# A change to a kernel

A Trainium2 kernel in raw Bass. Each change is traced through the code before it is run; then its result is given, and at the end why.

## The inputs

From the reference program:

~~~python
kernel_name = 'mk_macaron_d1_jaxref_r4_67c260'
~~~

The reference program's inputs, by name, type and shape:

~~~text
L0_attn_x: float32 [8, 1024, 256]
L0_attn_ln_g: float32 [256]
L0_attn_ln_b: float32 [256]
L0_attn_h1_w1: float32 [256, 1024]
L0_attn_h1_b1: float32 [1024]
L0_attn_h1_w2: float32 [1024, 256]
L0_attn_h1_b2: float32 [256]
L0_attn_h2_w1: float32 [256, 1024]
L0_attn_h2_b1: float32 [1024]
L0_attn_h2_w2: float32 [1024, 256]
L0_attn_h2_b2: float32 [256]
L0_attn_fm_w1: float32 [256, 1024]
L0_attn_fm_b1: float32 [1024]
L0_attn_fm_w2: float32 [1024, 256]
L0_attn_fm_b2: float32 [256]
L0_ffn_rms_w: float32 [256]
L0_ffn_gate_w: float32 [64, 256]
L0_ffn_w13: float32 [64, 256, 256]
L0_ffn_w2: float32 [64, 128, 256]
L0_ffn_sw_gate: float32 [256, 128]
L0_ffn_sw_up: float32 [256, 128]
L0_ffn_sw_down: float32 [128, 256]
~~~

## The kernel

This version passes the check below. Parts that the changes do not touch are left out, as marked.

~~~python
from contextlib import ExitStack
import concourse.bass as bass
import numpy as np
from concourse import mybir
fp32 = mybir.dt.float32
bf16 = mybir.dt.bfloat16
u32 = mybir.dt.uint32
ALU = mybir.AluOpType
ACT = mybir.ActivationFunctionType
AX = mybir.AxisListType
ds = bass.ds
P = 128
D = 256
KD = D // P
SEQS, SEQ = 8, 1024
TOKENS = SEQS * SEQ
TILES = TOKENS // P
GT = 4
GROUPS = TILES // GT
GW = GT * P
# ... lines 21 to 26 stand in the diff
        self.eng, self.sem, self.passed = eng, sem, passed
        self.total, self.n, self.first = 0, 0, 0
    def enter(self, i, per):
        self.first, self.n, self.per = self.total + i * per, 0, per
    def leave(self, times):
        assert self.n == self.per, (self.n, self.per)
        self.total, self.n, self.first = self.total + times * self.per, 0, self.total + times * self.per
# ... lines 34 to 37 left out
    def settle(self):
        self.eng.wait_ge(self.sem, self.first + self.n)
    def settle_alone(self):
        hold(self.eng, self.sem, self.first + self.n, self.passed)
# ... lines 42 to 47 left out
def rows(ap, g, tiles=GT):
    v = ap.rearrange("(g t p) n -> g p t n", t=tiles, p=P)
    return v[ds(g, 1), :, :, :].rearrange("a p t n -> p (a t) n")
class Semaphores:
    def __init__(self, nc, outer):
        self.nc, self.outer = nc, outer
        self.free, self.taken, self.spent, self.late, self.made = [], [], [], [], 0
    def take(self, gathers, late):
# ... lines 56 to 60 left out
        if gathers:
            self.made += 1
            return self.outer.enter_context(self.nc.semaphore(f"gathers{self.made}"))
# ... lines 64 to 78 left out
        self.free, self.spent, self.late = self.free + self.spent, [], []
# ... lines 80 to 83 left out
class Kit:
    def __init__(self, nc, ctx, outer, tag):
        self.nc, self.ctx, self.outer, self.tag = nc, ctx, outer, tag
    def sb(self, name, shape, dt=fp32):
        return self.ctx.enter_context(self.nc.sbuf_tensor(f"{self.tag}_{name}", shape, dt))
    def ps(self, name, shape, dt=fp32):
        return self.ctx.enter_context(self.nc.psum_tensor(f"{self.tag}_{name}", shape, dt))
    def sem(self, name, gathers=False, late=False):
        return self.outer.take(gathers, late)
# ... lines 93 to 103 left out
        self.xg, self.w13, self.w2 = tiles("xg", [P, CH, D]), tiles("w13", [P, KD, 2 * INNER]), tiles("w2", [P, D])
# ... lines 105 to 110 left out
def dispatch(nc, outer, tag, consts, routing, x, w, xn_d, base_d, home, early):
    RX, RN, RB, F = 6, 4, 5, 2
    with ExitStack() as ctx:
        kit = Kit(nc, ctx, outer, tag)
        sb, ps, sem = kit.sb, kit.ps, kit.sem
# ... lines 116 to 120 left out
        xn = [sb(f"xn{s}", [P, GT, D]) for s in range(RN)]
        base = [sb(f"base{s}", [P, GT, D]) for s in range(RB)]
# ... lines 123 to 132 left out
        chosen = [sb(f"chosen{s}", [P, 2, GT, EXPERTS], bf16) for s in range(F)]
        either = [sb(f"either{s}", [P, GT, EXPERTS], bf16) for s in range(F)]
        before = [sb(f"before{s}", [P, GT, EXPERTS], bf16) for s in range(F)]
# ... lines 136 to 139 left out
        gap_all, late = sb("gap_all", [P, TILES]), sb("late", [P, 2, TILES])
# ... lines 141 to 143 left out
        ps_t = [ps(f"ps_t{k}", [P, GW]) for k in range(KD)]
# ... lines 145 to 205 left out
        def _(pool):
# ... lines 207 to 256 left out
            for e in range(early.GATHERED):
                for part in range(CH):
                    pool.indirect_dma_start(
                        out=early.xg[e][:, part, :], out_offset=None, in_=xn_d,
                        in_offset=bass.IndirectOffsetOnAxis(ap=routing["lists"][:, e, part:part + 1], axis=0),
# ... lines 262 to 495 left out
def experts(nc, outer, tag, consts, routing, w, xn_d, y_d, home, early):
    R, F, X = 4, 2, 3
    fr = mybir.dt.float32r
    with ExitStack() as ctx:
        kit = Kit(nc, ctx, outer, tag)
        sb, ps, sem = kit.sb, kit.ps, kit.sem
        w13, w2, xg = early.w13, early.w2, early.xg
# ... lines 503 to 508 left out
        ps_t = [ps(f"ps_t{s}", [P, KD, CAP]) for s in range(F)]
# ... lines 510 to 550 left out
        def _(pool):
            outer.next_stage(pool)
            for e in range(early.GATHERED, EXPERTS):
                if e >= R:
                    pool.wait_ge(turned, e - R + 1)
                for c in range(CH):
                    pool.indirect_dma_start(
                        out=xg[e % R][:, c, :], out_offset=None, in_=xn_d,
                        in_offset=bass.IndirectOffsetOnAxis(ap=routing["lists"][:, e, c:c + 1], axis=0),
# ... lines 560 to 684 left out
class Home:
# ... lines 686 to 688 left out
        sb, sem = self.kit.sb, self.kit.sem
        self.room = sb("room", [P, 6, self.ROOM])
# ... lines 691 to 696 left out
    def load(self, sp):
        w = self.w
        for n in range(6):
            name = ("h1", "h2", "fm")[n // 2] + ("_w1", "_w2")[n % 2]
            form, size = (("(k p) f -> p k f", KD), ("(c p) d -> p c d", 1024 // P))[n % 2]
            sp.dma_start(self.room[:, n, :].rearrange("p (a b) -> p a b", a=size), w[name].rearrange(form, p=P)).then_inc(self.loaded[n], 16)
# ... lines 703 to 716 left out
    def round(self, act, n):
        act.wait_ge(self.loaded[n], 16)
        act.activation(self.part(n, 0), self.room[:, n, :], ACT.Copy).then_inc(self.rounded, 1)
# ... lines 720 to 726 stand in the diff
    H1, H2, FM = range(3)
    PER = 3 * FC
    HALVES = GROUPS
# ... lines 730 to 772 left out
    with ExitStack() as ctx:
        kit = Kit(nc, ctx, outer, tag)
        sb, ps, sem = kit.sb, kit.ps, kit.sem
        w1, w2, b1, b2 = home.w1, home.w2, home.b1, home.b2
        g_row, b_row, b2_row = home.g_row, home.b_row, home.b2_row
        room = home.room[:, :, :].rearrange("p n a -> p (n a)")
        n_t = [sb(f"n_t_{part}", [P, KD, GW], fr) for part in "hl"]
        m_t = [sb(f"m_t_{part}", [P, KD, GW], fr) for part in "hl"]
        hid_pair = [sb(f"hid{s}", [P, 2, GW], fr) for s in range(PARTS)]
        hid = [[pair[:, part, :] for part in range(2)] for pair in hid_pair]
        over_hid = [nc.alloc_sbuf_tensor_at(f"final_total{11 + s}", [P, GT, D], fp32, offset=nc.sbuf_base - 2 * 4 * 2 * GW + s * 4 * 2 * GW) for s in range(2)]
        gelu = [sb(f"gelu{s}", [P, GW]) for s in range(GELUS)]
        proj = room[:, 4096:6144].rearrange("p (m k n) -> p m k n", m=2, k=KD)
        w2_rows = sb("w2_rows", [P, GT, D])
        scores = sb("scores", [P, 2, CW + P])
        state = [sb(f"state{s}", [P, KD, D]) for s in range(2)]
# ... lines 789 to 795 stand in the diff
        u_eps, u_r1, p_eps, p_r1 = [sb(f"small{k}", [P, GT]) for k in range(4)]
        x_under, x_root, o_under = [sb(f"{c}", [P, 2, GT]) for c in ("x_under", "x_root", "o_under")]
        x_r1, x_rr = x_root[:, 0, :], x_root[:, 1, :]
# ... lines 799 to 816 stand in the diff
        work = [ps(f"work{s}", [P, GW]) for s in range(2)]
        def split_up(flat, first, count, size, form, **sizes):
            return [flat[:, first + s * size:first + (s + 1) * size].rearrange(form, **sizes) for s in range(count)]
        def flat(tile, form):
            return tile[:, :, :].rearrange(form)
# ... lines 822 to 833 stand in the diff
        ps_y = [bank[:, :].rearrange("p (c d) -> p c d", c=CH) for bank in (acc[1], acc[2])]
        at = [home.weights_at]
        def over(name, shape):
            size = 4 * int(np.prod(shape[1:]))
            at[0] += size
            assert at[0] <= home.weights_at + 6 * 16384
            return nc.alloc_sbuf_tensor_at(f"final_{name}", shape, fp32, offset=at[0] - size)
        FR, FY, FF, FE, FS = 13, 4, 2, 4, 4
        sw_gate, sw_up, sw_down = over("sw_gate", [P, KD, INNER]), over("sw_up", [P, KD, INNER]), over("sw_down", [P, D])
        total = [over(f"total{s}", [P, GT, D]) for s in range(6)]
# ... lines 844 to 852 stand in the diff
        f_silu, f_hidden = [[over(f"{name}{s}", [P, GW]) for s in range(FF)] for name in ("silu", "hidden")]
        f_gate, f_up = [ring[0], ring[2]], [ring[1], acc[0]]
        f_down = [bank[:, :].rearrange("p (t d) -> p t d", t=2) for bank in (acc[1], acc[2])]
        def slot(g):
            return (g if g < FE else g - FE) % FF
        halves_due = [2] + [3 if i < 8 else 2 for i in range(GROUPS - FE - 1)]
# ... lines 859 to 864 left out
        def over_by(g):
            if g < FE:
# ... lines 867 to 877 stand in the diff
            return zn[:, j % 2, 0, :, :]
        def n_of(j):
            return zn[:, j % 2, 1, :, :]
        early_state, late_state = [t_rows[:, 2 * c:2 * c + 2, :] for c in range(2)]
# ... lines 882 to 885 left out
        base_loaded = [sem(f"base_loaded{s}") for s in range(XR)]
# ... lines 887 to 903 stand in the diff
        y_rows_loaded, out_stored = [sem(f"y_rows_loaded{s}") for s in range(FY)], [sem(f"out_stored{s}") for s in range(FS)]
        odds_ready, f_step, f_scaled, halved = sem("odds_ready", late=True), sem("f_step", late=True), sem("f_scaled", late=True), sem("halved", late=True)
        last_weighed = sem("last_weighed", late=True)
        f_normed, f_turned, xf_t_ready, sw_weighed = sem("f_normed", late=True), sem("f_turned", late=True), sem("xf_t_ready", late=True), sem("sw_weighed")
# ... lines 908 to 925 left out
        def scattered(sems, h):
            return sems[h % 2], 16 * 2 * GT * (h // 2 + 1)
# ... lines 928 to 934 left out
        def _(sp):
            FILLS = 16
            SPAN = SLOTS // FILLS // P
            def load_base(j):
                if j >= XR:
                    sp.wait_ge(x_stored[j % XR], 16 * (j // XR))
                sp.dma_start(x1_of(j), rows(base_d, j)).then_inc(base_loaded[j % XR], 16)
            def store(j):
# ... lines 943 to 958 stand in the diff
                if e >= WR:
# ... lines 960 to 964 left out
                sp.dma_start(e_w2[e % WR], w["w2"][e, :, :]).then_inc(e_w2_loaded[e % WR], 16)
# ... lines 966 to 971 stand in the diff
                if 2 <= j:
                    store(j - 2)
                    if j + 2 < HALVES:
# ... lines 975 to 981 stand in the diff
            sp.wait_ge(x_stored[(HALVES - 3) % XR], 16 * (HALVES // XR))
            def load_total(g):
                if g >= FR:
                    sp.wait_ge(out_stored[(g - FR) % FS], 16 * ((g - FR) // FS + 1))
                sp.dma_start(total_of(g), rows(base1_d, g)).then_inc(total_landed(g)[0], 16)
            def store_out(g):
# ... lines 988 to 993 left out
                sp.dma_start(rows(out, g), total_of(g)).then_inc(out_stored[g % FS], 16)
# ... lines 995 to 1004 left out
            for h in (HALVES - 2, HALVES - 1):
                sp.wait_ge(*scattered(xs_scattered, h))
            for e in range(YR):
                load_slots(e)
            sp.wait_ge(y2_zeroed, 16 * FILLS)
            def load_y_rows(g):
                if g >= FY:
# ... lines 1012 to 1028 stand in the diff
                    sp.wait_ge(hid_used, item(HALVES, FC - 1) + 1)
                    load_total(FE)
                    load_total(FE + 1)
                if EXPERTS - 12 <= e < EXPERTS and (EXPERTS - e) % 2 == 0:
                    load_total(FE + 2 + (e - (EXPERTS - 12)) // 2)
                if e == EXPERTS - 1:
                    load_total(FR - 1)
            for s in range(OR):
                sp.wait_ge(y_stored[s], 16 * CH * (EXPERTS // OR))
# ... lines 1038 to 1048 left out
        def _(pool):
            outer.next_stage(pool)
            steps = 0
            def gather(j):
                if j:
                    pool.wait_ge(added, 8 * j)
                for t in range(GT):
                    for k in range(2):
                        pool.indirect_dma_start(
                            out=ye[:, t, k, :], out_offset=None, in_=y_d,
                            in_offset=bass.IndirectOffsetOnAxis(ap=routing["slots"][:, j * GT + t, k:k + 1], axis=0),
                        ).then_inc(rows_loaded if j else first_rows[t], 16)
            def scales(j, of, var, eps, r1, ready, last):
# ... lines 1062 to 1066 left out
                pool.tensor_tensor(r1[:, :], eps[:, :], consts["minus_half"][:, 0:GT], ALU.pow).then_inc(ready if last else pool_step, 1)
                steps += not last
            def first_roots():
                pool.wait_ge(x_ready, 2)
                for a in (1, 0):
                    pool.tensor_tensor(x_root[:, a, :], x_under[:, a, :], consts["minus_half"][:, 0:GT], ALU.pow).then_inc(x_scales, 1)
            def row_roots(j):
                pool.wait_ge(x_ready, 2 * (j + 1))
                pool.tensor_tensor(x_root[:, :, :], x_under[:, :, :], consts["minus_half"][:, :].rearrange("p (a t) -> p a t", a=2), ALU.pow).then_inc(x_scales, 1)
            def out_roots(h):
                pool.wait_ge(o_ready, 2 * (h + 1))
                pool.tensor_tensor(affine[:, 0:2, h * GT:(h + 1) * GT], o_under[:, :, :], consts["minus_half"][:, :].rearrange("p (a t) -> p a t", a=2), ALU.pow).then_inc(o_rooted, 1)
# ... lines 1079 to 1084 stand in the diff
                for t in range(GT):
                    dst = before[:, t, :] if t < GT - 1 else carry[(h + 1) % 2][:, :]
                    src = before[:, t - 1, :] if t else carry[h % 2][:, :]
                    if t:
# ... lines 1089 to 1095 stand in the diff
                    pool.wait_ge(last_weighed, GT)
                if h == 0:
                    pool.wait_ge(xs_zeroed, 16 * 16)
# ... lines 1099 to 1116 stand in the diff
                pool.wait_ge(z_ready, GT * (j + 1))
                for t in range(GT):
# ... lines 1119 to 1124 left out
            def mask(j):
                for c in range(2):
                    pool.wait_ge(scores_out, 2 * j + c + 1)
                    for lo, _, _ in score_blocks(j, c):
                        tile = scores[:, c, lo:lo + P]
# ... lines 1130 to 1140 stand in the diff
            for j in range(HALVES):
                h = j - 2
# ... lines 1143 to 1156 left out
                if h >= 0:
                    scatter_rows(h)
# ... lines 1159 to 1182 stand in the diff
                        in_=y[e % OR][:, c, :], in_offset=None,
                    ).then_inc(y_stored[e % OR], 16)
            for s in range(OR):
                pool.wait_ge(y_stored[s], 16 * CH * (EXPERTS // OR))
            for g in range(GROUPS - 1):
                t = GT - 1
                first, second, row = y_rows[g % FY][:, 0, t, :], y_rows[g % FY][:, 1, t, :], total_of(g)[:, t, :]
                pool.wait_ge(odds_ready, 1 + 2 * (g + 1))
                pool.tensor_tensor(first, first, second, ALU.add).then_inc(last_weighed, 1)
                pool.wait_ge(last_weighed, GT + 2 * g + 1)
                pool.wait_ge(f_shared, 2 * (g + 1))
                pool.tensor_tensor(row, row, first, ALU.add).then_inc(last_weighed, 1)
        @block.scalar
        def _(act):
            act.activation(table_in[:, :], consts["partition"][:, :], ACT.Gelu)
            def turned_hi(j, what, dst, ready):
                for k in range(KD):
                    act.wait_ge(work_full[k], work_use(k, j, what) + 1)
                    act.activation(dst[0][:, k, :], work[k][:, :], ACT.Copy).then_inc(ready, 1)
# ... lines 1202 to 1273 left out
            def f_copy_turned(g):
                if over_by(g):
                    act.wait_ge(f_gate_up_ready, over_by(g))
                for k in range(KD):
                    act.wait_ge(f_turned, g + 1)
                    act.activation(xf_t[slot(g)][:, k, :], f_turned_in(g)[k][:, :], ACT.Copy).then_inc(xf_t_ready, 1)
# ... lines 1280 to 1348 left out
            for e in range(EXPERTS):
# ... lines 1350 to 1357 left out
                n = e - (EXPERTS - 14)
                if 0 <= n < 2 * GT:
# ... lines 1360 to 1367 stand in the diff
                    act.wait_ge(halved, 2)
                    act.wait_ge(y_rows_loaded[g % FY], 2 * 16 * (g // FY + 1))
# ... lines 1370 to 1375 stand in the diff
            f_silu_of(FE + 1)
            f_copy_turned(FE + 2)
            for t in range(GT):
                f_normalise(FE + 3, t)
            weigh_rows(0, groups_by(1))
            for g in range(FE + 1, GROUPS):
                if g + 2 < GROUPS:
                    f_copy_turned(g + 2)
# ... lines 1384 to 1390 left out
        def _(dve):
            def add_first(j):
# ... lines 1393 to 1395 left out
                for t in range(GT):
                    dve.scalar_tensor_tensor(x1[:, t, :], ye[:, t, 0, :], routing["halves"][:, j * GT + t, 0:1], x1[:, t, :], ALU.mult, ALU.add).then_inc(added, 1)
            def add_second(j):
                x1 = x1_of(j)
                for t in range(GT):
                    dve.wait_ge(added, 8 * j + t + 1)
                    dve.scalar_tensor_tensor(x1[:, t, :], ye[:, t, 1, :], routing["halves"][:, j * GT + t, 1:2], x1[:, t, :], ALU.mult, ALU.add).then_inc(added, 1)
# ... lines 1403 to 1434 left out
            def choose(j):
# ... lines 1436 to 1443 left out
                dve.tensor_tensor(gap_all[:, h * GT:(h + 1) * GT], top8[:, :, 1], top8[:, :, 0], ALU.subtract).then_inc(gap_done, 1)
                dve.wait_ge(index_done, GT * (h + 1))
# ... lines 1446 to 1453 stand in the diff
                    expert[:, :, :].unsqueeze(3).broadcast_to(full), ALU.is_equal).then_inc(chosen_done, 1)
                dve.wait_ge(chosen_done, h + 1)
                dve.tensor_tensor(either[:, :, :], chosen[:, 0, :, :], chosen[:, 1, :, :], ALU.add).then_inc(either_ready, 1)
            def places(j):
                h = j - 2
                counts_before = work[0][:, 0:GT * EXPERTS].rearrange("p (t e) -> p t e", t=GT)
                dve.wait_ge(work_full[0], work_use(0, j, PLACES) + 1)
                dve.tensor_tensor(place_in, chosen[:, :, :, :], counts_before.unsqueeze(1).broadcast_to([P, 2, GT, EXPERTS]), ALU.mult).then_inc(place_in_done, 1)
# ... lines 1462 to 1495 stand in the diff
                dve.wait_ge(x_scales, j + 2)
                for t in range(GT):
# ... lines 1498 to 1513 left out
            def residual_first(j):
                dve.wait_ge(u_scales, j + 1)
                for t in range(GT):
                    dve.scalar_tensor_tensor(t_rows[:, t, :], t_rows[:, t, :], u_mv[:, t, 0:1], g_row[:, :], ALU.subtract, ALU.mult).then_inc(t_step, 1)
            def residual_second(j):
                dve.wait_ge(sums_done, 12 * (j + 1))
                for t in range(GT):
                    dve.wait_ge(t_step, 16 * j + t + 1)
                    dve.scalar_tensor_tensor(t_rows[:, t, :], t_rows[:, t, :], u_r1[:, t:t + 1], z_of(j)[:, t, :], ALU.mult, ALU.add).then_inc(t_step, 1)
# ... lines 1523 to 1567 left out
            def add_state(j, n):
# ... lines 1569 to 1573 left out
                dst, src = state_after(j, n), work[bank][:, :].rearrange("p (k d) -> p k d", k=KD)
# ... lines 1575 to 1720 left out
            def f_add_rows(g, part, rows_first):
                xs, ys, tiles = total_of(g), y_rows[g % FY], (2 * part, 2 * part + 1) if part == 0 or g == GROUPS - 1 else (2 * part,)
                dve.wait_ge(y_rows_loaded[g % FY], 2 * 16 * (g // FY + 1))
# ... lines 1724 to 1747 left out
            def split_weights(e):
                dve.wait_ge(we_rounded, e + 1)
                if e >= EF:
                    dve.wait_ge(gate_up_ready, e - EF + 1)
                dve.tensor_tensor(w13_lo[e % EF], e_w13[e % WR], w13_hi[e % EF].bitcast(fp32), ALU.subtract).then_inc(we_split, 1)
            def split_rows(e):
                dve.wait_ge(xe_rounded, e + 1)
# ... lines 1755 to 1760 stand in the diff
                    dve.wait_ge(y_ready, e - EF + 1)
                dve.tensor_tensor(e_hidden[e % EF], e_silu[e % EF], ps_gu[e % EF][:, 1, :], ALU.mult).then_inc(hidden_ready, 1)
            out_scales(last)
            split_weights(0)
            for t in range(GT):
                dve.wait_ge(normed, GT * last + t + 1)
                dve.tensor_tensor(xn_of(last)[:, t, :], xn_of(last)[:, t, :], rms_w[:, :], ALU.mult).then_inc(last_weighed, 1)
# ... lines 1768 to 1772 left out
            for t in range(GT):
                dst = before[:, t, :] if t < GT - 1 else carry[(last + 1) % 2][:, :]
# ... lines 1775 to 1777 left out
                dve.tensor_tensor(dst, src, either[:, t, :], ALU.add).then_inc(counted, 1)
# ... lines 1779 to 1815 left out
        def _(pe):
# ... lines 1817 to 2031 left out
            def f_gate_up(g):
                pe.wait_ge(xf_t_ready, KD * (g + 1))
                if over_by(g):
                    pe.wait_ge(f_hidden_ready, over_by(g))
                for wt, dst in ((sw_gate, f_gate[slot(g)]), (sw_up, f_up[slot(g)])):
                    for k in range(KD):
                        last = pe.matmul(dst[:, :], wt[:, k, :], xf_t[slot(g)][:, k, :], start=(k == 0), stop=(k == KD - 1))
                last.then_inc(f_gate_up_ready, 1)
# ... lines 2040 to 2060 left out
            f_gate_up(2)
            f_down_of(1)
            f_turn(3)
            f_gate_up(3)
            f_down_of(2)
            f_down_of(3)
            def turn_slots(e):
                pe.wait_ge(*slots_landed(e))
                if e >= EF:
# ... lines 2070 to 2076 stand in the diff
                pe.wait_ge(xe_split, e + 1)
                if e >= EF:
                    pe.wait_ge(hidden_ready, e - EF + 1)
                terms = ((w13_hi, x_hi), (w13_lo, x_hi), (w13_hi, x_lo))
                for half in range(2):
                    n = 0
                    for k in range(KD):
                        for wt, xt in terms:
                            last = pe.matmul(ps_gu[e % EF][:, half, :], wt[e % EF][:, k, half * INNER:(half + 1) * INNER], xt[e % EX][:, k, :], start=(n == 0), stop=(n == 2 * len(terms) - 1))
                            n += 1
                last.then_inc(gate_up_ready, 1)
            def expert_down(e):
                pe.wait_ge(hidden_ready, e + 1)
                pe.wait_ge(e_w2_loaded[e % WR], 16 * (e // WR + 1))
                if e >= EF:
                    pe.wait_ge(y_copied, e - EF + 1)
                elif e == 0:
                    pe.wait_ge(f_shared, 2 * FE)
# ... lines 2095 to 2102 left out
            for e in range(EXPERTS):
# ... lines 2104 to 2106 left out
                    gate_up(e + 1)
                if e == EXPERTS - 6:
# ... lines 2109 to 2118 stand in the diff
            f_turn(FE + 2)
            f_down_of(FE)
            for g in range(FE + 1, GROUPS):
                if g + 2 < GROUPS:
                    f_turn(g + 2)
                if g + 1 < GROUPS:
                    f_gate_up(g + 1)
                f_down_of(g)
def constants(nc, ctx, outer, affine):
    kit = Kit(nc, ctx, outer, "const")
    sb = kit.sb
    c = {
        "eye": sb("eye", [P, P]), "earlier": sb("earlier", [P, P], bf16), "ones": sb("ones", [P, P], bf16),
# ... lines 2132 to 2137 left out
    with ExitStack() as own:
        block = own.enter_context(nc.Block())
        @block.gpsimd
        def _(pool):
            fills = [("eye", 0.0), ("earlier", 1.0), ("ones", 1.0), ("zeros", 0.0), ("minus_half", -0.5), ("signs", -1.0)]
            for name, value in fills:
                pool.memset(c[name][:, :], value).then_inc(filled, 1)
            pool.wait_ge(filled, len(fills))
            pool.affine_select(out=c["eye"][:, :], in_=c["eye"][:, :], compare_op=ALU.not_equal, fill=1.0,
                               base=0, pattern=[[-1, P]], channel_multiplier=1).then_inc(filled, 1)
            pool.memset(c["signs"][:, 0:GT], -0.5).then_inc(filled, 1)
            pool.affine_select(out=c["earlier"][:, :], in_=c["earlier"][:, :], compare_op=ALU.is_gt, fill=0.0,
                               base=0, pattern=[[1, P]], channel_multiplier=-1).then_inc(filled, 1)
            for name, step, n, mult in (("iota_e", 1, EXPERTS, 0), ("iota_c", 1, CAP, 0), ("partition", 1, 1, 1)):
                pool.iota(c[name][:, :], pattern=[[step, n]], base=0, channel_multiplier=mult,
                          allow_small_or_imprecise_dtypes=True).then_inc(filled, 1)
            pool.wait_ge(filled, len(fills) + 6)
    return c
def build(nc, x, w, aw, out):
    with ExitStack() as outer, ExitStack() as ctx:
        xn_d = nc.dram_tensor("xn_rows", (TOKENS, D), fp32, kind="Internal").ap()
        base_d = nc.dram_tensor("base_rows", (TOKENS, D), fp32, kind="Internal").ap()
        y_d = nc.dram_tensor("expert_rows", (SLOTS + 1, D), fp32, kind="Internal").ap()
        signals = Semaphores(nc, outer)
        kit = Kit(nc, ctx, signals, "routing")
        affine = kit.sb("affine", [P, 5, TILES])
        consts = constants(nc, ctx, signals, affine)
        signals.keep()
        lists = affine[:, 0:2, :].rearrange("p a t -> p (a t)").bitcast(u32).rearrange("p (e c) -> p e c", c=CH)
        routing = {"lists": lists, "slots": kit.sb("slots", [P, TILES, 2], u32),
# ... lines 2168 to 2170 left out
        out_rows = out.rearrange("b s d -> (b s) d")
        with ExitStack() as held:
            home = Home(nc, held, signals, aw, rms_w, w["rms_w"])
            signals.keep()
            early = Early(nc, home.kit, w)
            signals.keep()
            dispatch(nc, signals, "dispatch0", consts, routing, x_rows, w, xn_d, base_d, home, early)
            signals.end_stage()
            home.make_weights()
# ... lines 2180 to 2189 stand in the diff
    import concourse.bacc as _bacc
# ... lines 2191 to 2205 left out
~~~

## The check

Each version is built for the chip and then run in the instruction-level simulator with its race detector on. The run must end, and the outputs must be finite and agree with the reference within bounds. A version can fail by a data race, a semaphore race, a deadlock, NaN or inf, wrong values, a read of memory that it has not written, or a refusal by the build. The simulator fills memory that was never written with NaN and refuses most reads of bytes that still belong to an earlier tile.

## Change 1, to the kernel above

~~~diff
--- before.py
+++ after.py
@@ -21,6 +21,7 @@
 EXPERTS, INNER, CAP = 64, 128, 256
 CH = CAP // P
 SLOTS = EXPERTS * CAP
+TAGS, PITCH = 2, 272
 LN_EPS, RMS_EPS = 1e-5, 1e-6
 class Count:
     def __init__(self, eng, sem, passed):
@@ -720,7 +721,7 @@
     def subtract(self, dve, n):
         dve.wait_ge(self.rounded, n + 1)
         dve.tensor_tensor(self.part(n, 1), self.room[:, n, :], self.part(n, 0).bitcast(fp32), ALU.subtract).then_inc(self.split, 1)
-def attention_to_end(nc, outer, tag, consts, routing, home, w, base_d, y_d, base1_d, xs_d, meta_d, y2_d, out):
+def attention_to_end(nc, outer, tag, consts, routing, home, w, base_d, y_d, base1_d, xs_d, y2_d, out):
     fr = mybir.dt.float32r
     FC = 1024 // P
     RING, GELUS, PARTS, LAG = 3, 2, 3, 2
@@ -789,7 +790,8 @@
         zn = room[:, 0:4096].rearrange("p (j a t d) -> p j a t d", j=2, a=2, t=GT)
         x1 = room[:, 6144:10240].rearrange("p (j t d) -> p j t d", j=XR, t=GT)
         ye = room[:, 10240:12288].rearrange("p (t k d) -> p t k d", t=GT, k=2)
-        t_rows = sb("t_rows", [P, GT, D])
+        t_tagged = sb("t_rows", [P, GT, D + TAGS])
+        t_rows = t_tagged[:, :, 0:D]
         table_in = sb("table_in", [P, 1])
         x_bn, u_bn, p_bn = [sb(f"{c}_bn", [P, GT, 6]) for c in "xup"]
         x_mv, u_mv, p_mv = [sb(f"{c}_mv", [P, GT, 2]) for c in "xup"]
@@ -799,18 +801,19 @@
         o_bn, o_mv = sb("o_bn", [P, GT, 6]), sb("o_mv", [P, GT, 2])
         affine, gap_all = routing["affine"], routing["gap"]
         gate, rms_w = home.gate, home.rms_w
-        xn = sb("xn", [P, GT, D])
+        x_tagged = sb("xn", [P, GT, D + TAGS])
+        xn = x_tagged[:, :, 0:D]
         xn_t = w2_rows[:, :, :].rearrange("p t d -> p (t d)").rearrange("p (k n) -> p k n", k=KD)
         place_in = scores[:, :, :].rearrange("p c n -> p (c n)")[:, 0:2 * GT * EXPERTS].rearrange("p (k t e) -> p k t e", k=2, t=GT)
         top8, top8_at = sb("top8", [P, GT, 8]), sb("top8_at", [P, GT, 8], u32)
         expert, place, late = sb("expert", [P, 2, GT]), sb("place", [P, 2, GT]), sb("late", [P, 2, GT])
         kept, second = sb("kept", [P, 2, GT]), sb("second", [P, 2, GT])
-        slot_half, meta_half = sb("slot_half", [P, 2, GT]), sb("meta_half", [P, 2, GT])
-        slot_at, meta_at, row_id = [[sb(f"{name}{s}", [P, 2, GT], u32) for s in range(2)] for name in ("slot_at", "meta_at", "row_id")]
+        slot_half = sb("slot_half", [P, 2, GT])
+        slot_lane, tag_sum = sb("slot_lane", [P, CH]), [sb(f"tag_sum{s}", [P, CH]) for s in range(2)]
+        slot_at = [sb(f"slot_at{s}", [P, 2, GT], u32) for s in range(2)]
         chosen, either = sb("chosen", [P, 2, GT, EXPERTS], bf16), sb("either", [P, GT, EXPERTS], bf16)
         before, carry = sb("before", [P, GT - 1, EXPERTS], bf16), [sb(f"carry{s}", [P, EXPERTS], bf16) for s in range(2)]
         lane, spare_half = sb("lane", [P, 2, GT]), sb("spare_half", [P, 2, GT])
-        spare_id = chosen[:, :, :, :].rearrange("p k t e -> p (k t e)").bitcast(u32)[:, 0:SLOTS // P]
         zero = consts["zeros"][:, :].bitcast(fp32)
         ring = [ps(f"ring{s}", [P, GW]) for s in range(RING)]
         acc = [ps(f"acc{s}", [P, GW]) for s in range(3)]
@@ -822,12 +825,12 @@
         WR, YR, OR, EF, EX = 8, 8, 8, 2, 3
         e_w13 = split_up(room, 10240, 4, 512, "p (k f) -> p k f", k=KD) + split_up(room, 0, 4, 512, "p (k f) -> p k f", k=KD)
         e_w2 = [room[:, 6144 + s * D:6144 + (s + 1) * D] for s in range(WR)]
-        xg = split_up(room, 4096, 4, 512, "p (c d) -> p c d", c=CH)
+        xg = split_up(room, 4096, 3, CH * PITCH, "p (c d) -> p c d", c=CH)
         y = split_up(room, 2048, 4, 512, "p (c d) -> p c d", c=CH)
         w13_hi, w13_lo = [split_up(flat(tile, "p k n -> p (k n)"), 0, EF, 512, "p (k f) -> p k f", k=KD) for tile in n_t]
         x_hi, x_lo = [split_up(flat(tile, "p k n -> p (k n)"), 0, 2, 512, "p (k n) -> p k n", k=KD) + [spare[:, :].rearrange("p (k n) -> p k n", k=KD)] for tile, spare in zip(m_t, hid[0])]
         e_silu, e_hidden = [[flat(tile, "p k d -> p (k d)")[:, s * CAP:(s + 1) * CAP] for s in range(EF)] for tile in state]
-        xn_last = t_rows[:, :, :]
+        xn_last = t_rows
         who = gelu[0][:, 0:EXPERTS * CH].bitcast(u32).rearrange("p (e c) -> p e c", c=CH)
         ps_t = [ring[s][:, :].rearrange("p (k n) -> p k n", k=KD) for s in range(EF)]
         ps_gu = [bank[:, :].rearrange("p (a n) -> p a n", a=2) for bank in (ring[2], acc[0])]
@@ -844,9 +847,10 @@
         halves = over("halves", [P, 2, TILES])
         f_scale, f_shift, f_work, f_odds = [over(name, [P, TILES]) for name in ("scale", "shift", "work", "odds")]
         total += [over("total6", [P, GT, D]), over("total7", [P, GT, D]), xn, t_rows]
-        total = [tile[:, :, :] for tile in total + [w2_rows] + over_hid]
+        total = [tile[:, :, 0:D] for tile in total + [w2_rows] + over_hid]
         y_rows = [over(f"y_rows{s}", [P, 2, GT, D]) for s in range(FY)]
-        xg += [y_rows[2][:, s // 2, CH * (s % 2):CH * (s % 2 + 1), :] for s in range(4)]
+        for held, count in ((y_rows[2], 3), (y_rows[1], 2)):
+            xg += split_up(held[:, :, :, :].rearrange("p k t d -> p (k t d)"), 0, count, CH * PITCH, "p (c d) -> p c d", c=CH)
         y += [y_rows[3][:, s // 2, CH * (s % 2):CH * (s % 2 + 1), :] for s in range(4)]
         xf = [over(f"xf{s}", [P, GT, D]) for s in range(FF)]
         xf_t = [over(f"xf_t{s}", [P, KD, GW]) for s in range(FF)]
@@ -867,11 +871,14 @@
                 return max(0, g - FF + 1)
             return FE if g < FE + FF else g - FF + 1
         def xn_of(h):
-            return xn[:, :, :] if h < HALVES - 1 else xn_last
+            return xn if h < HALVES - 1 else xn_last
+        def tagged(h):
+            return x_tagged if h < HALVES - 1 else t_tagged
         def x1_of(j):
             return x1[:, j % XR, :, :]
         def total_of(g):
             return total[g % FR] if g < HALVES - 2 else x1_of(g)
+        xs_flat = xs_d.rearrange("s (w a) -> (s w) a", a=1)
         def t_order(j):
             return (1, 0) if j % 2 == 0 else (0, 1)
         def z_of(j):
@@ -887,17 +894,17 @@
         rows_loaded, added = sem("rows_loaded", gathers=True), sem("added")
         first_rows, gathered = routing["gathered"], 2 * 16 * EXPERTS // GT
         x_stored = [sem(f"x_stored{s}") for s in range(XR)]
-        fills, xs_zeroed, y2_zeroed, meta_filled = sem("fills"), sem("xs_zeroed"), sem("y2_zeroed"), sem("meta_filled")
+        fills, xs_zeroed, y2_zeroed, tagged_rows = sem("fills"), sem("xs_zeroed"), sem("y2_zeroed"), sem("tagged_rows")
         o_stats, o_ready, o_rooted, o_scaled = sem("o_stats"), sem("o_ready"), sem("o_rooted"), sem("o_scaled")
         x_ready = sem("x_ready")
         normed, based, weighed, x_turned = sem("normed"), sem("based"), sem("weighed"), sem("x_turned")
         max_done, index_done, gap_done, expert_done = sem("max_done"), sem("index_done"), sem("gap_done"), sem("expert_done")
         chosen_done, either_ready, counted = sem("chosen_done"), sem("either_ready"), sem("counted")
         place_in_done, place_ready, slot_step, slots_ready = sem("place_in_done"), sem("place_ready"), sem("slot_step"), sem("slots_ready")
-        xs_scattered, meta_scattered = [[sem(f"{name}{s}", gathers=True) for s in range(2)] for name in ("xs_scattered", "meta_scattered")]
+        xs_scattered = [sem(f"xs_scattered{s}", gathers=True) for s in range(2)]
         w13_loaded, e_w2_loaded = [sem(f"w13_loaded{s}", late=True) for s in range(WR)], [sem(f"e_w2_loaded{s}", late=True) for s in range(WR)]
         slots_loaded, y_stored = [sem(f"slots_loaded{s}") for s in range(YR - XR)] + base_loaded, [sem(f"y_stored{s}", gathers=True) for s in range(OR)]
-        who_loaded, slots_turned, xe_rounded, xe_split = sem("who_loaded"), sem("slots_turned"), sem("xe_rounded"), sem("xe_split")
+        who_ready, tag_read, slots_turned, xe_rounded, xe_split = sem("who_ready"), sem("tag_read"), sem("slots_turned"), sem("xe_rounded"), sem("xe_split")
         we_rounded, we_split, gate_up_ready, silu_ready = sem("we_rounded"), sem("we_split"), sem("gate_up_ready"), sem("silu_ready")
         hidden_ready, y_ready, y_copied = sem("hidden_ready"), sem("y_ready"), sem("y_copied")
         sw_loaded, total_loaded = sem("sw_loaded"), [sem(f"total_loaded{s}") for s in range(10)]
@@ -943,16 +950,15 @@
                 sp.wait_ge(based, GT * (j + 1))
                 sp.dma_start(rows(base1_d, j), x1_of(j)).then_inc(x_stored[j % XR], 16)
             def fill_zeros(dst, n, done):
-                out = dst.rearrange("(n p r) (a d) -> n p (r a) d", n=FILLS, p=P, d=D // 2)
-                sp.dma_start(out[n, :, :, :], zero.unsqueeze(1).broadcast_to([P, 2 * SPAN, D // 2])).then_inc(done, 16)
+                per = dst.shape[1] * SPAN // (D // 2)
+                out = dst.rearrange("(n p r) w -> n p (r w)", n=FILLS, p=P).rearrange("n p (a d) -> n p a d", d=D // 2)
+                sp.dma_start(out[n, :, :, :], zero.unsqueeze(1).broadcast_to([P, per, D // 2])).then_inc(done, 16)
             load_base(0)
             for t in range(GT):
                 sp.wait_ge(first_rows[t], gathered + 16 * 2)
             load_base(1)
             load_base(2)
             load_base(3)
-            sp.wait_ge(fills, 1)
-            sp.dma_start(meta_d[0:SLOTS, :].rearrange("(p m) a -> p (m a)", p=P), spare_id).then_inc(meta_filled, 16)
             for n in range(FILLS):
                 fill_zeros(xs_d[0:SLOTS, :], n, xs_zeroed)
             def load_w13(e):
@@ -966,6 +972,7 @@
             def load_slots(e):
                 if e >= YR:
                     sp.wait_ge(slots_turned, e - YR + 1)
+                    sp.wait_ge(tag_read, e - YR + 1)
                 rows_of = xs_d[0:SLOTS, :].rearrange("(e p c) h -> e p c h", p=P, c=CH)
                 sp.dma_start(xg[e % YR], rows_of[e, :, :, :]).then_inc(slots_loaded[e % YR], 16)
             for j in range(HALVES):
@@ -975,7 +982,7 @@
                         load_base(j + 2)
                 if 2 <= j < 2 + FILLS // 2:
                     for n in range(2):
-                        fill_zeros(y2_d[0:2 * TOKENS, :], 2 * (j - 2) + n, y2_zeroed)
+                        fill_zeros(y2_d[SLOTS:SLOTS + 2 * TOKENS, :], 2 * (j - 2) + n, y2_zeroed)
             sp.wait_ge(added, 8 * HALVES)
             sp.wait_ge(t_step, 16 * (HALVES - 2) + 8)
             sp.wait_ge(x_stored[(HALVES - 4) % XR], 16 * (HALVES // XR))
@@ -1012,17 +1019,13 @@
                     sp.wait_ge(f_added, tiles_added(g - FY))
                     sp.wait_ge(last_weighed, GT + 2 * (g - FY + 1))
                 for k in range(2):
-                    sp.dma_start(y_rows[g % FY][:, k, :, :], rows(y2_d[k * TOKENS:(k + 1) * TOKENS, :], g)).then_inc(y_rows_loaded[g % FY], 16)
+                    sp.dma_start(y_rows[g % FY][:, k, :, :], rows(y2_d[SLOTS + k * TOKENS:SLOTS + (k + 1) * TOKENS, :], g)).then_inc(y_rows_loaded[g % FY], 16)
             for e in range(YR, EXPERTS + 3):
                 if e < EXPERTS:
                     load_slots(e)
                     load_w13(e)
                 if WR <= e - 3:
                     load_w2(e - 3)
-                if e == YR + 1:
-                    for h in (HALVES - 2, HALVES - 1):
-                        sp.wait_ge(*scattered(meta_scattered, h))
-                    sp.dma_start(who, meta_d[0:SLOTS, :].rearrange("(p e c) a -> p e (c a)", p=P, c=CH)).then_inc(who_loaded, 16)
                 if e == EXPERTS - 18:
                     for h in range(HALVES - 2 - XR, HALVES - 2):
                         sp.wait_ge(x_stored[h % XR], 16 * (h // XR + 1))
@@ -1079,6 +1082,9 @@
             def weigh(h):
                 pool.wait_ge(normed, GT * (h + 1))
                 pool.tensor_tensor(xn_of(h), xn_of(h), rms_w[:, :].unsqueeze(1).broadcast_to([P, GT, D]), ALU.mult).then_inc(weighed, 1)
+                tag(h)
+            def tag(h):
+                pool.tensor_scalar(tagged(h)[:, :, D], lane[:, 0, :], float(SLOTS + h * GW), None, ALU.add).then_inc(tagged_rows, 1)
             def counts(h):
                 pool.wait_ge(either_ready, h + 1)
                 pool.wait_ge(counted, 4 * h)
@@ -1089,7 +1095,8 @@
                         pool.wait_ge(counted, 4 * h + t)
                     pool.tensor_tensor(dst, src, either[:, t, :], ALU.add).then_inc(counted, 1)
             def scatter_rows(h, first=0, last=2 * GT):
-                pool.wait_ge(slots_ready, 4 * (h + 1))
+                pool.wait_ge(slots_ready, 2 * (h + 1))
+                pool.wait_ge(tagged_rows, h + 1)
                 if h < HALVES - 1:
                     pool.wait_ge(weighed, h + 1)
                 else:
@@ -1099,18 +1106,9 @@
                 for n in range(first, last):
                     t, k = n // 2, n % 2
                     pool.indirect_dma_start(
-                        out=xs_d, out_offset=bass.IndirectOffsetOnAxis(ap=slot_at[h % 2][:, k, t:t + 1], axis=0),
-                        in_=xn_of(h)[:, t, :], in_offset=None,
+                        out=xs_flat, out_offset=bass.IndirectOffsetOnAxis(ap=slot_at[h % 2][:, k, t:t + 1], axis=0),
+                        in_=tagged(h)[:, t, 0:D + 1 + k], in_offset=None,
                     ).then_inc(xs_scattered[h % 2], 16)
-            def scatter_meta(h, first=0, last=2 * GT):
-                if h == 0:
-                    pool.wait_ge(meta_filled, 16)
-                for n in range(first, last):
-                    t, k = n // 2, n % 2
-                    pool.indirect_dma_start(
-                        out=meta_d, out_offset=bass.IndirectOffsetOnAxis(ap=meta_at[h % 2][:, k, t:t + 1], axis=0),
-                        in_=row_id[h % 2][:, k, t:t + 1], in_offset=None,
-                    ).then_inc(meta_scattered[h % 2], 16)
             def sums(j):
                 xs, zs = x1_of(j), z_of(j)
                 pool.wait_ge(n_ready, 8 * (j + 1))
@@ -1130,11 +1128,14 @@
                         pool.affine_select(out=tile, in_=tile, compare_op=ALU.is_ge, fill=0.0, base=0,
                                            pattern=[[1, P]], channel_multiplier=-1).then_inc(masked, 1)
             gather(0)
-            pool.iota(spare_id, pattern=[[1, SLOTS // P]], base=2 * TOKENS, channel_multiplier=SLOTS // P).then_inc(fills, 1)
-            pool.wait_ge(fills, 1)
             pool.iota(lane[:, :, :], pattern=[[TOKENS, 2], [P, GT]], base=0, channel_multiplier=1,
                       allow_small_or_imprecise_dtypes=True).then_inc(fills, 1)
             pool.memset(carry[0][:, :], 0.0).then_inc(fills, 1)
+            pool.iota(slot_lane[:, :], pattern=[[1, CH]], base=0, channel_multiplier=CH,
+                      allow_small_or_imprecise_dtypes=True).then_inc(fills, 1)
+            for tile in (x_tagged, t_tagged):
+                pool.memset(tile[:, :, D + 1], float(TOKENS)).then_inc(fills, 1)
+            pool.wait_ge(fills, 5)
             first_roots()
             gather(1)
             sums(0)
@@ -1159,24 +1160,20 @@
                 mask(j)
                 if j + 1 < HALVES:
                     sums(j + 1)
-                if h >= 0:
-                    scatter_meta(h)
             last = HALVES - 1
             scales(last, u_stats, u_mv[:, :, 1], u_eps, u_r1, u_scales, True)
             scales(last, p_stats, p_mv[:, :, 1], p_eps, p_r1, p_scales, True)
             out_roots(last - 1)
             weigh(last - 1)
+            tag(last)
             counts(last - 1)
-            scatter_rows(last - 1, 0, 4)
+            scatter_rows(last - 1, 0, 2)
             out_roots(last)
-            scatter_rows(last - 1, 4, 8)
-            scatter_meta(last - 1, 0, 7)
+            scatter_rows(last - 1, 2, 8)
             scatter_rows(last)
-            scatter_meta(last - 1, 7, 8)
-            scatter_meta(last)
-            pool.wait_ge(who_loaded, 16)
             for e in range(EXPERTS):
                 pool.wait_ge(y_copied, e + 1)
+                pool.wait_ge(who_ready, e + 1)
                 for c in range(CH):
                     pool.indirect_dma_start(
                         out=y2_d, out_offset=bass.IndirectOffsetOnAxis(ap=who[:, e, c:c + 1], axis=0),
@@ -1360,8 +1357,6 @@
                     f_normalise(FE + n // GT, n % GT)
                 if e == EXPERTS - 4:
                     f_copy_turned(FE)
-                if e == EXPERTS - 1:
-                    f_copy_turned(FE + 1)
             def weigh_rows(first, last):
                 for g in range(first, last):
                     t, i = GT - 1, g * GT + GT - 1
@@ -1370,6 +1365,7 @@
                     for k in range(2):
                         act.activation(y_rows[g % FY][:, k, t, :], y_rows[g % FY][:, k, t, :], ACT.Copy, scale=halves[:, k, i:i + 1]).then_inc(odds_ready, 1)
             copy_y(EXPERTS - 1)
+            f_copy_turned(FE + 1)
             f_silu_of(FE)
             for t in range(GT):
                 f_normalise(FE + 2, t)
@@ -1446,8 +1442,6 @@
                 dve.tensor_copy(expert[:, :, :], top8_at[:, :, 0:2].rearrange("p t k -> p k t")).then_inc(expert_done, 1)
             def mark(h):
                 full = [P, 2, GT, EXPERTS]
-                if h == 0:
-                    dve.wait_ge(meta_filled, 16)
                 dve.wait_ge(expert_done, h + 1)
                 dve.tensor_tensor(
                     chosen[:, :, :, :], consts["iota_e"][:, :].unsqueeze(1).unsqueeze(1).broadcast_to(full),
@@ -1462,34 +1456,25 @@
                 dve.wait_ge(place_in_done, h + 1)
                 dve.tensor_reduce(place[:, :, :], place_in, AX.X, ALU.add).then_inc(place_ready, 1)
             def slots(h):
-                first = 9 * h
+                first = 6 * h
                 if h >= 2:
                     dve.wait_ge(*scattered(xs_scattered, h - 2))
-                    dve.wait_ge(*scattered(meta_scattered, h - 2))
                 elif h == 0:
-                    dve.wait_ge(fills, 3)
+                    dve.wait_ge(fills, 5)
                 dve.tensor_scalar(spare_half[:, :, :], lane[:, :, :], 0.5, (SLOTS + h * GW) / 2, ALU.mult, ALU.add).then_inc(slot_step, 1)
-                dve.tensor_scalar(row_id[h % 2][:, :, :], lane[:, :, :], float(h * GW), None, ALU.add).then_inc(slot_step, 1)
                 dve.wait_ge(place_ready, h + 1)
                 dve.tensor_scalar(kept[:, :, :], place[:, :, :], CAP - 1.0, None, ALU.min).then_inc(slot_step, 1)
                 dve.tensor_scalar(second[:, :, :], place[:, :, :], float(P), None, ALU.is_ge).then_inc(slot_step, 1)
                 dve.wait_ge(slot_step, first + 1)
                 dve.scalar_tensor_tensor(late[:, :, :], place[:, :, :], float(CAP), spare_half[:, :, :], ALU.is_ge, ALU.mult).then_inc(slot_step, 1)
-                dve.wait_ge(slot_step, first + 3)
+                dve.wait_ge(slot_step, first + 2)
                 dve.scalar_tensor_tensor(slot_half[:, :, :], expert[:, :, :], float(P), kept[:, :, :], ALU.mult, ALU.add).then_inc(slot_step, 1)
-                dve.scalar_tensor_tensor(meta_half[:, :, :], kept[:, :, :], float(SLOTS // P // 2), expert[:, :, :], ALU.mult, ALU.add).then_inc(slot_step, 1)
+                dve.wait_ge(slot_step, first + 5)
+                dve.scalar_tensor_tensor(slot_half[:, :, :], second[:, :, :], 0.5 - P, slot_half[:, :, :], ALU.mult, ALU.add).then_inc(slot_step, 1)
                 dve.wait_ge(slot_step, first + 6)
-                dve.scalar_tensor_tensor(slot_half[:, :, :], second[:, :, :], 0.5 - P, slot_half[:, :, :], ALU.mult, ALU.add).then_inc(slot_step, 1)
-                dve.wait_ge(slot_step, first + 7)
-                dve.scalar_tensor_tensor(meta_half[:, :, :], second[:, :, :], 0.5 - SLOTS / 2, meta_half[:, :, :], ALU.mult, ALU.add).then_inc(slot_step, 1)
-                dve.wait_ge(slot_step, first + 8)
                 dve.tensor_tensor(slot_half[:, :, :], slot_half[:, :, :], late[:, :, :], ALU.max).then_inc(slots_ready, 1)
-                dve.wait_ge(slot_step, first + 9)
-                dve.tensor_tensor(meta_half[:, :, :], meta_half[:, :, :], late[:, :, :], ALU.max).then_inc(slots_ready, 1)
-                dve.wait_ge(slots_ready, 4 * h + 1)
-                dve.tensor_scalar(slot_at[h % 2][:, :, :], slot_half[:, :, :], 2.0, None, ALU.mult).then_inc(slots_ready, 1)
-                dve.wait_ge(slots_ready, 4 * h + 2)
-                dve.tensor_scalar(meta_at[h % 2][:, :, :], meta_half[:, :, :], 2.0, None, ALU.mult).then_inc(slots_ready, 1)
+                dve.wait_ge(slots_ready, 2 * h + 1)
+                dve.tensor_scalar(slot_at[h % 2][:, :, :], slot_half[:, :, :], 2.0 * PITCH, None, ALU.mult).then_inc(slots_ready, 1)
             def make_z(j):
                 if j >= 2:
                     dve.wait_ge(t_step, 16 * (j - 2) + 8)
@@ -1755,6 +1740,9 @@
                 if e >= EX:
                     dve.wait_ge(gate_up_ready, e - EX + 1)
                 dve.tensor_tensor(x_lo[e % EX], ps_t[e % EF], x_hi[e % EX].bitcast(fp32), ALU.subtract).then_inc(xe_split, 1)
+                dve.tensor_tensor(tag_sum[e % 2][:, :], xg[e % YR][:, :, D], xg[e % YR][:, :, D + 1], ALU.add).then_inc(tag_read, 1)
+                dve.wait_ge(tag_read, e + 1)
+                dve.scalar_tensor_tensor(who[:, e, :], slot_lane[:, :], float(e * CAP), tag_sum[e % 2][:, :], ALU.add, ALU.max).then_inc(who_ready, 1)
             def gated(e):
                 dve.wait_ge(silu_ready, e + 1)
                 if e >= EF:
@@ -2070,7 +2058,7 @@
                     pe.wait_ge(xe_split, e - EF + 1)
                 for k in range(KD):
                     for c in range(CH):
-                        last = pe.transpose(ps_t[e % EF][:, k, c * P:(c + 1) * P], xg[e % YR][:, c, k::KD], consts["eye"][:, :])
+                        last = pe.transpose(ps_t[e % EF][:, k, c * P:(c + 1) * P], xg[e % YR][:, c, k:D:KD], consts["eye"][:, :])
                 last.then_inc(slots_turned, 1)
             def gate_up(e):
                 pe.wait_ge(we_split, e + 1)
@@ -2109,10 +2097,8 @@
                     f_turn(FE)
                 if e == EXPERTS - 2:
                     f_turn(FE + 1)
-                if e == EXPERTS - 1:
-                    pe.wait_ge(xe_split, EXPERTS)
-                    f_gate_up(FE)
                 expert_down(e)
+            f_gate_up(FE)
             pe.wait_ge(hidden_ready, EXPERTS)
             f_gate_up(FE + 1)
             pe.wait_ge(y_copied, EXPERTS)
@@ -2180,10 +2166,9 @@
             experts(nc, signals, "experts0", consts, routing, w, xn_d, y_d, home, early)
             signals.end_stage()
             base1_d = nc.dram_tensor("base1_rows", (TOKENS, D), fp32, kind="Internal").ap()
-            xs_d = nc.dram_tensor("slot_rows", (SLOTS + 2 * TOKENS, D), fp32, kind="Internal").ap()
-            meta_d = nc.dram_tensor("slot_ids", (SLOTS + 2 * TOKENS, 1), u32, kind="Internal").ap()
-            y2_d = nc.dram_tensor("token_rows", (2 * TOKENS + SLOTS, D), fp32, kind="Internal").ap()
-            attention_to_end(nc, signals, "attention", consts, routing, home, w, base_d, y_d, base1_d, xs_d, meta_d, y2_d, out_rows)
+            xs_d = nc.dram_tensor("slot_rows", (SLOTS + 2 * TOKENS, PITCH), fp32, kind="Internal").ap()
+            y2_d = nc.dram_tensor("token_rows", (SLOTS + 2 * TOKENS, D), fp32, kind="Internal").ap()
+            attention_to_end(nc, signals, "attention", consts, routing, home, w, base_d, y_d, base1_d, xs_d, y2_d, out_rows)
 _FFN = ["rms_w", "gate_w", "w13", "w2", "sw_gate", "sw_up", "sw_down"]
 _ATTN = ["x", "ln_g", "ln_b"] + [f"{m}_{p}" for m in ("h1", "h2", "fm") for p in ("w1", "b1", "w2", "b2")]
 def kernel(**inputs):
~~~

### Trace

1. The diff in order.
- `TAGS, PITCH = 2, 272`; the `meta_d` argument goes.
- `t_rows` and `xn` become slices `[:, :, 0:D]` of 258-word rows. `meta_half`, `meta_at`, `row_id` and `spare_id` go; `slot_lane` and `tag_sum` come.
- `xg` becomes eight 544-word slots in `room`, `y_rows[2]` and `y_rows[1]`.
- `tagged` and `xs_flat` come. The semaphores `meta_filled`, `meta_scattered` and `who_loaded` go; `tagged_rows`, `who_ready` and `tag_read` come.
- `fill_zeros` takes the row width. The zeroed and read part of `y2_d` moves to begin at SLOTS.
- `load_slots` gains a `tag_read` wait. The `who` load goes.
- Pool: `tag`, a scatter of 257 or 258 words, new fills, a new tail order.
- Act and PE: `f_copy_turned(FE + 1)` and `f_gate_up(FE)` move behind the expert loop.
- DVE: `slots` is shortened; `split_rows` computes `who`.
- `xs_d` becomes 272 wide.

2. Are the indices right? Slot 32767 times 272 is 8,912,624, below 2^24, so `2.0 * PITCH` stays exact in fp32. Place 130 of expert 3 gives half-value 3*128 + 130 + 0.5 - 128 = 386.5 and slot 773 = 3*256 + 2*2 + 1, the (e p c) position p=2, c=1. The last write ends at 8,912,624 + 258, inside 8,912,896.

3. Do the tags decode? The first tag is 16384 + h*512 + 128t + p. With k=0 only 257 words go, so word 257 stays zero from the fill. With k=1 the added 8192 gives SLOTS + TOKENS + token. `load_y_rows` reads exactly those rows. An empty slot sums to 0, and `max` picks e*256 + 2p + c, a unique spare row below SLOTS. The values agree.

4. Does the fill cover 272 words? SPAN is 8, so `per` is 272*8/128 = 17 for `xs_d` and 16 for `y2_d`. Words 256 to 271 of every readable slot are written, and pool waits `xs_zeroed` 256 before its first scatter.

5. Counts in `slots`: spare 1, kept 2, second 3, late 4, half 5, half 6, so `first = 6 * h`. The waits +1, +2, +5 and +6 name the needed producers. `slots_ready` gains two per half, and the scatter waits `2 * (h + 1)`. `fills` gets lane, carry, slot_lane and two memsets, five in all; both waits ask for 5.

6. Space. `xg` in `room` ends at 4096 + 1632 = 5728, short of `e_w2` at 6144. `y_rows[2]` holds 1632 of 2048 words and `y_rows[1]` 1088. The removed 32-byte tiles offset the new ones, so the SBUF sum hardly moves.

7. Tag writes against scatters. `weigh(h)` waits `normed`, then `tag(h)` overwrites column D, which scatter h-1 read. The act writer of `xn` stands in left-out lines, but the same single buffer was already rewritten each half. `tag(last)` writes another column than any `t_rows` user. `tagged_rows` reaches 16, which is what `scatter_rows(15)` needs.

8. The scatter's shape: `out=xs_flat` has rows of one word and the source 257 or 258. Whether the builder takes this as a run from the index is not shown; the Trainium skill does not say. It stays a risk of refusal.

9. The tag read in `split_rows`: DVE waits `xe_rounded`, which follows the PE transposes, which follow `slots_landed`. So `xg` has landed. Reuse of a slot waits `tag_read` e-7. `who` lies in `gelu[0]`; `split_rows(0)` needs slots scattered after all halves, so the gelu users are behind it.

10. The moved work. `f_gate_up(4)` writes `ring[0]` and `ring[1]`, which are `ps_t`. The dropped `xe_split` 64 wait is still met by `gate_up(63)`, earlier on PE. Act reaches `f_copy_turned(5)` after `copy_y(63)`, whose `expert_down(63)` precedes `f_gate_up(4)` on PE. `f_gate_up(5)` waits `hidden_ready` 64 and that copy. No cycle appears.

11. Which orders went with the removed `who` load? Before, SP ran `sp.wait_ge(y2_zeroed, 16 * FILLS)`, then in the loop at e = 9 issued the `who` DMA, and pool's `pool.wait_ge(who_loaded, 16)` stood before its first write to `y2_d`. So the zero fills of `y2_d` came before every expert scatter through that semaphore. Now pool waits only `y_copied` and `who_ready`.

12. Does another chain carry that order for e = 0? `who_ready` 1 comes from DVE, from `xe_rounded`, from the transposes, from `load_slots(0)`. SP issues `load_slots(0..7)` ahead of its `y2_zeroed` wait:
`for e in range(YR): load_slots(e)` then `sp.wait_ge(y2_zeroed, 16 * FILLS)`.
`y_copied` 1 adds the weight loads of expert 0 and `f_shared` 8. The printed later loop loads weights only from expert 8 on, so those of expert 0 fall before the wait, in left-out lines. The waits on `added`, `t_step` and `x_stored` name other work.

13. Are the bytes shared? The fills write `y2_d[SLOTS:SLOTS + 2 * TOKENS, :]`, and a filled slot of expert 0 scatters to SLOTS + token in that range. The fills are issued at j = 2 to 9 on SP, long before, so the values probably survive. But the Trainium skill's DMA page says completion is not FIFO per issuing engine, and that the completion semaphore is the ordering available. A later slot load landing on the same queue therefore does not prove the fill landed. Pool never waits `y2_zeroed` in the printed expert section; lines 1143 to 1156 are not shown.

14. Weighing. Arithmetic, counts, space and the moved PE work close. Step 11 leaves two DRAM writes to `y2_d`, a zero fill and the scatters of experts 0 to 7, with no semaphore chain between them on any schedule. The unusual scatter shape of step 8 is a smaller risk of refusal. The forecast is a data race on `y2_d`.

Verdict before the run: it fails with a data race (chance of passing: 36 in 100).

### Result

The version passed the check. It also gave the right result on a Trainium2 chip.

## Why change 1 passed

A near version failed with a data race:

~~~text
RaceCondition: Single-core race (core 0)
WRITE(token_rows) without proper synchronization with prior op WRITE(token_rows) that updates gathers101 to 32, but this WRITE only waited on gathers101 >= 0. Both are SDMA packets (numbered per (queue, engine) ring, over the whole run, in the order their producers registered them): prior is packets on SWDGE queue 0 (qPoolDynamic) engines 8,9,10,11,12,13,14,15 (#393 on engine 0); current is packets on SWDGE queue 0 (qPoolDynamic) engines 0,1,2,3,4,5,6,7,8,9,10,11,12,13,14,15 (#405 on engine 0): the two DMAs spray these bytes over their engines differently (or the simulator does not know which  [cut]
[cut]
~~~

From that version to this one (the hunks that bear on the fault; 4 others are left out):

~~~diff
--- before.py
+++ after.py
@@ -810,4 +810,5 @@
         kept, second = sb("kept", [P, 2, GT]), sb("second", [P, 2, GT])
         slot_half = sb("slot_half", [P, 2, GT])
+        slot_lane, tag_sum = sb("slot_lane", [P, CH]), [sb(f"tag_sum{s}", [P, CH]) for s in range(2)]
         slot_at = [sb(f"slot_at{s}", [P, 2, GT], u32) for s in range(2)]
         chosen, either = sb("chosen", [P, 2, GT, EXPERTS], bf16), sb("either", [P, GT, EXPERTS], bf16)
@@ -1019,5 +1020,5 @@
                     sp.wait_ge(last_weighed, GT + 2 * (g - FY + 1))
                 for k in range(2):
-                    sp.dma_start(y_rows[g % FY][:, k, :, :], rows(y2_d[1 + k * TOKENS:1 + (k + 1) * TOKENS, :], g)).then_inc(y_rows_loaded[g % FY], 16)
+                    sp.dma_start(y_rows[g % FY][:, k, :, :], rows(y2_d[SLOTS + k * TOKENS:SLOTS + (k + 1) * TOKENS, :], g)).then_inc(y_rows_loaded[g % FY], 16)
             for e in range(YR, EXPERTS + 3):
                 if e < EXPERTS:
@@ -1084,5 +1085,5 @@
                 tag(h)
             def tag(h):
-                pool.tensor_scalar(tagged(h)[:, :, D], lane[:, 0, :], 1.0 + h * GW, None, ALU.add).then_inc(tagged_rows, 1)
+                pool.tensor_scalar(tagged(h)[:, :, D], lane[:, 0, :], float(SLOTS + h * GW), None, ALU.add).then_inc(tagged_rows, 1)
             def counts(h):
                 pool.wait_ge(either_ready, h + 1)
@@ -1131,7 +1132,9 @@
                       allow_small_or_imprecise_dtypes=True).then_inc(fills, 1)
             pool.memset(carry[0][:, :], 0.0).then_inc(fills, 1)
+            pool.iota(slot_lane[:, :], pattern=[[1, CH]], base=0, channel_multiplier=CH,
+                      allow_small_or_imprecise_dtypes=True).then_inc(fills, 1)
             for tile in (x_tagged, t_tagged):
                 pool.memset(tile[:, :, D + 1], float(TOKENS)).then_inc(fills, 1)
-            pool.wait_ge(fills, 4)
+            pool.wait_ge(fills, 5)
             first_roots()
             gather(1)
@@ -1738,5 +1741,7 @@
                     dve.wait_ge(gate_up_ready, e - EX + 1)
                 dve.tensor_tensor(x_lo[e % EX], ps_t[e % EF], x_hi[e % EX].bitcast(fp32), ALU.subtract).then_inc(xe_split, 1)
-                dve.tensor_tensor(who[:, e, :], xg[e % YR][:, :, D], xg[e % YR][:, :, D + 1], ALU.add).then_inc(who_ready, 1)
+                dve.tensor_tensor(tag_sum[e % 2][:, :], xg[e % YR][:, :, D], xg[e % YR][:, :, D + 1], ALU.add).then_inc(tag_read, 1)
+                dve.wait_ge(tag_read, e + 1)
+                dve.scalar_tensor_tensor(who[:, e, :], slot_lane[:, :], float(e * CAP), tag_sum[e % 2][:, :], ALU.add, ALU.max).then_inc(who_ready, 1)
             def gated(e):
                 dve.wait_ge(silu_ready, e + 1)
@@ -2163,5 +2168,5 @@
             base1_d = nc.dram_tensor("base1_rows", (TOKENS, D), fp32, kind="Internal").ap()
             xs_d = nc.dram_tensor("slot_rows", (SLOTS + 2 * TOKENS, PITCH), fp32, kind="Internal").ap()
-            y2_d = nc.dram_tensor("token_rows", (1 + 2 * TOKENS, D), fp32, kind="Internal").ap()
+            y2_d = nc.dram_tensor("token_rows", (SLOTS + 2 * TOKENS, D), fp32, kind="Internal").ap()
             attention_to_end(nc, signals, "attention", consts, routing, home, w, base_d, y_d, base1_d, xs_d, y2_d, out_rows)
 _FFN = ["rms_w", "gate_w", "w13", "w2", "sw_gate", "sw_up", "sw_down"]
~~~

The most fragile place is the destination row of an empty slot. Its two tag words keep the zero fill, so `tag_sum` is 0, yet all 256 rows of each expert are still scattered to `y2_d`. This line keeps every destination distinct: `dve.scalar_tensor_tensor(who[:, e, :], slot_lane[:, :], float(e * CAP), tag_sum[e % 2][:, :], ALU.add, ALU.max)`. It gives an empty slot row e*256 + 2p + c, at most 16383. A real tag is at least `SLOTS` = 16384, so it wins the max, and it is unique per token and choice.

In the near version `who` was the bare sum. Every empty slot therefore named row 0 of a table with `1 + 2 * TOKENS` rows. The message reports two SWDGE writes to `token_rows`, the later having waited only on `gathers101 >= 0`. The cut text does not name the row; likely it is row 0, because the differing lines remove exactly that sharing. The old kernel was protected by `spare_id`, an iota that gave each slot its own row.

The deciding rule, shown by the message, is that scatters without a wait between them must not share rows. Since `load_y_rows` began at row 1, nothing printed read row 0, so the near fault probably concerned the checker only; a chip run of it is not shown.

The trace in hindsight. Step 13 went wrong, and step 14, which rests on it; step 11 is right that the order through `who_loaded` went. From "completion is not FIFO per issuing engine" it concluded that a later slot load "does not prove the fill landed". The DMA page's own example of that rule is a later k = 1 DMA against an earlier k = 16 one. The page also says that each engine's semaphore increment is strongly ordered, landing only after every earlier write from that engine.

The fills `out[n, :, :, :]` and the loads `rows_of[e, :, :, :]` both have 128 partitions outermost, so by the page's rule k = 16 for each. SP issues the fills first. A full count for `load_slots(0)`, awaited in `turn_slots`, therefore covers them, and `who_ready` follows from it. Step 14's "no semaphore chain" is false. How the checker credits this order is not printed.

Step 3 did find "a unique spare row below SLOTS", but it treated this as decoding and never asked what two scatters to one row would do. The second risk, the scatter shape of step 8, did not occur.

To carry over. When row ids for a scatter are recomputed, check that the unused rows also get distinct destinations across DMAs that no wait separates. Before calling two HWDGE DMAs of one queue unordered, work out k for both and ask whether the later full count covers the earlier writes.
